# A change to a kernel

A Trainium2 kernel in raw Bass. Each change is traced through the code before it is run; then its result is given, and at the end why.

## The inputs

The reference program's inputs, by name, type and shape:

~~~text
L0_attn_x: float32 [32, 256, 128]
L0_attn_wq: float32 [128, 1024]
L0_attn_wk_down: float32 [128, 64]
L0_attn_wv_down: float32 [128, 64]
L0_attn_wk_up: float32 [32, 128]
L0_attn_wv_up: float32 [32, 128]
L0_attn_wo: float32 [1024, 128]
L0_ffn_g1: float32 [128]
L0_ffn_be1: float32 [128]
L0_ffn_mix_w: float32 [128, 128]
L0_ffn_mix_b: float32 [128]
L0_ffn_g2: float32 [128]
L0_ffn_be2: float32 [128]
L0_ffn_router_w: float32 [128, 8]
L0_ffn_w1: float32 [8, 128, 512]
L0_ffn_b1: float32 [8, 512]
L0_ffn_w2: float32 [8, 512, 128]
L0_ffn_b2: float32 [8, 128]
~~~

## The kernel

This version passes the check below. Parts that the changes do not touch are left out, as marked.

~~~python
from contextlib import ExitStack
import concourse.bass as bass
from concourse import mybir
F32 = mybir.dt.float32
I32 = mybir.dt.int32
U32 = mybir.dt.uint32
F32R = mybir.dt.float32r
BF16 = mybir.dt.bfloat16
ALU = mybir.AluOpType
ACT = mybir.ActivationFunctionType
AX = mybir.AxisListType
P = 128
# ... lines 13 to 15 left out
HEADS = 8
GROUPS = 2
REP = HEADS // GROUPS
LAT = 32
EXPERTS = 8
BLOCK = 2 * P
# ... lines 22 to 24 left out
class Item:
    def __init__(self, group, off, count, size=4):
        self.group, self.off, self.count, self.size = group, off, count, size
        self.parity, self.slot = off % 2, off % 4
    def shift(self, d):
        return Item(self.group, self.off + d, self.count, self.size)
    def pair_shift(self, d):
        return Item(self.group, self.off // 2 + d, self.count // 2, self.size // 2)
    def exists(self):
        return not isinstance(self.group, int) or 0 <= self.size * self.group + self.off < self.count
    def n(self, per, k=0):
        return self.group * (self.size * per) + (self.off * per + k) if per else k
    def uses(self, per=16, ring=2):
        return self.group * (self.size // ring * per) + (self.off // ring + 1) * per
def wait(eng, sem, value):
    if not isinstance(value, int) or value > 0:
        eng.wait_ge(sem, value)
# ... lines 42 to 45 left out
def in_fours(eng, count, step, before=1, after=1, first=1):
    for i in range(-before, 4 * first):
        step(Item(0, i, count))
    if first < count // 4 - 1:
        with eng.Fori(first, count // 4 - 1) as j:
            for off in range(4):
                step(Item(j, off, count))
    for i in range(count - 4, count + after):
        step(Item(0, i, count))
def build(nc, x, wq, wk_down, wv_down, wk_up, wv_up, wo, g1, be1, mix_w, mix_b, g2, be2, router_w, w1, b1, w2, b2, out):
    NB, T, D = x.shape
    F = w1.shape[2]
    FT = F // P
    QT = T // P
    assert D == P and QT == 2 and NB % 8 == 0 and FT == 4
    TILES = NB * QT
    SCALE = float(P) ** -0.5
    HB = HEADS
    x_t = x.rearrange("b (t p) d -> b p t d", p=P)
    pair_t = out.rearrange("b t d -> (b t) d").rearrange("(n t p) d -> n p t d", n=NB // 2, p=P)
    TOKENS = NB * T
    REGION = TOKENS + BLOCK
    BLOCKS = 2 * TOKENS // BLOCK + EXPERTS
    SPARE = EXPERTS * REGION
    assert BLOCKS % 4 == 0
    queue_d = nc.dram_tensor("queue_scratch", [SPARE + EXPERTS * BLOCK, ROW], F32).ap()
# ... lines 72 to 78 stand in the diff
            return ctx.enter_context(nc.semaphore(name))
        bank = [ctx.enter_context(nc.psum_tensor(f"bank{i}", [P, 512], F32)) for i in range(8)]
        SC, PT, YL, PA, PC = bank[0:2], bank[2], bank[3], bank[4:6], bank[6:8]
        ident = sb("ident", [P, P])
        ident_bf = sb("ident_bf", [P, P], BF16)
# ... lines 84 to 97 stand in the diff
        wkv_lo = sb("wkv_lo", [P, GROUPS, 4, LAT], F32R)
        wvo = sb("wvo", [P, GROUPS, P])
        vecT = sb("vecT", [P, 36])
        mix_sb = sb("mix_sb", [P, P])
        mixb_bc = sb("mixb_bc", [P, P])
        m1 = sb("m1", [P, P])
        c1 = sb("c1", [P, P])
        rw_sb = sb("rw_sb", [P, EXPERTS])
# ... lines 106 to 112 stand in the diff
        ones_bf = sb("ones_bf", [P, P], BF16)
        pad_rows = sb("pad_rows", [P, 2, ROW])
# ... lines 115 to 120 stand in the diff
        xT_lo = sb("xT_lo", [P, T], F32R, part=attention)
        qs = sb("qs", [P, 2, HEADS, T], F32R, part=attention)
        ks = sb("ks", [P, 2, GROUPS, T], F32R, part=attention)
        vT = sb("vT", [P, GROUPS, T], part=attention)
        v_sb = sb("v_sb", [P, 2, QT, GROUPS, LAT], part=attention)
        negm = sb("negm", [P, 2, QT, HEADS], part=attention)
# ... lines 127 to 134 stand in the diff
        st1 = sb("st1", [P, QT, 6], part=attention)
        mv1 = sb("mv1", [P, QT, 2], part=attention)
        ve1 = sb("ve1", [P, QT], part=attention)
        r1 = sb("r1", [P, QT], part=attention)
        u1 = sb("u1", [P, 3, QT], part=attention)
        rr1 = sb("rr1", [P, QT], part=attention)
# ... lines 141 to 176 left out
        steps_of = sb("steps_of", [P, TOKENS // BLOCK], part=attention)
        block_no = sb("block_no", [P, BLOCKS], part=attention)
        region = sb("region", [P, EXPERTS], part=attention)
        amount = sb("amount", [P, EXPERTS], part=attention)
        filled = sb("filled", [P, EXPERTS, TOKENS // BLOCK], part=attention)
# ... lines 182 to 184 left out
        past = sb("past", [P, BLOCKS, EXPERTS], part=attention)
        past_n = sb("past_n", [P, BLOCKS, EXPERTS], part=attention)
        block_expert = sb("block_expert", [P, BLOCKS], part=attention)
        block_start = sb("block_start", [P, BLOCKS], part=attention)
        block_row = sb("block_row", [P, BLOCKS], part=attention)
# ... lines 190 to 197 stand in the diff
        gate_b = sb("gate_b", [P, 2, 2])
        dest = sb("dest", [P, 4, 2], U32)
        yb = sb("yb", [P, 4, 2, D])
        yv = sb("yv", [P, 2, 2, RT, D])
        acc1 = sb("acc1", [P, RT, D])
# ... lines 203 to 205 left out
        ve3 = sb("ve3", [P, RT])
        r3 = sb("r3", [P, 2, RT])
        mr3 = sb("mr3", [P, RT])
        nb3 = sb("nb3", [P, 2, RT])
        o_sb = sb("o_sb", [P, 2, RT, D])
# ... lines 211 to 218 stand in the diff
        xb_in = [S[f"xb_in{i}"] for i in range(4)]
        y_sent = [S[f"y_sent{i}"] for i in range(4)]
        yv_in = [S["yv_in0"], S["yv_in1"]]
        o_out = [S["o_out0"], S["o_out1"]]
        w_in = [S[f"w_in{i}"] for i in range(5)]
        const_ready, set_pe, set_act, set_dve = (S[n] for n in "const_ready set_pe set_act set_dve".split())
        s1_pe, s1_act, s1_dve = S["s1_pe"], S["s1_act"], S["s1_dve"]
        sc_done, max_done, exp_done, pt_done, pv_done = (S[n] for n in "sc_done max_done exp_done pt_done pv_done".split())
        pt_act, pt_dve = S["pt_act"], S["pt_dve"]
        a_pe, a_act, a_dve, a_pool = (S[n] for n in "a_pe a_act a_dve a_pool".split())
        b_pe, b_act, b_dve, b_pool = (S[n] for n in "b_pe b_act b_dve b_pool".split())
        r_pe, r_act, r_dve, r_pool = (S[n] for n in "r_pe r_act r_dve r_pool".split())
# ... lines 231 to 237 stand in the diff
        S1 = 7
        A_PE, A_ACT, A_DVE, A_POOL = 3, 2, 7, 9
        B_PE, B_ACT, B_DVE, B_POOL = 3, 2, 9, 4
        R_DVE = 30
# ... lines 242 to 248 stand in the diff
            if h in ACT_HEADS:
                wait(eng, pt_act, b.n(NA, sum(k <= h for k in ACT_HEADS)))
            else:
                wait(eng, pt_dve, b.n(ND, sum(k <= h and k not in ACT_HEADS for k in range(HEADS))))
        def lag(b, h, d):
            return b.shift((h - d) // HEADS), (h - d) % HEADS
        block = ctx.enter_context(nc.Block())
        @block.sync
        def _(sp):
            sp.dma_start(wq_sb[:], wq.rearrange("d (h k) -> d h k", h=HEADS)).then_inc(w_in[0], 16)
            sp.dma_start(up_sb[:, 0, :], wk_up).then_inc(w_in[0], 16)
            sp.dma_start(up_sb[:, 1, :], wv_up).then_inc(w_in[0], 16)
            sp.dma_start(wkv_sb[:, 0], wk_down.rearrange("d (g l) -> d g l", g=GROUPS)).then_inc(w_in[0], 16)
            sp.dma_start(wkv_sb[:, 1], wv_down.rearrange("d (g l) -> d g l", g=GROUPS)).then_inc(w_in[0], 16)
            sp.dma_start(wo_sb[:], wo.rearrange("(h k) d -> k h d", h=HEADS)).then_inc(w_in[1], 16)
            sp.dma_start(vec_sb[0:32, :], b1.rearrange("e (f p) -> (e f) p", p=P)).then_inc(w_in[2], 16)
            for n, v in enumerate((g1, be1, g2, be2)):
                sp.dma_start(vec_sb[32 + n:33 + n, :], v.rearrange("(a d) -> a d", a=1)).then_inc(w_in[2], 16)
# ... lines 267 to 275 stand in the diff
                    wait(sp, s1_pe, c.n(S1, 1 - 2 * S1))
                    sp.dma_start(xq[:, p], x_t[dyn(c)]).then_inc(xq_in[p], 16)
                c, p = i, i.parity
# ... lines 279 to 284 stand in the diff
            for n in range(EXPERTS):
                sp.dma_start(queue_d[SPARE + n * BLOCK:SPARE + (n + 1) * BLOCK, :].rearrange("(m p) d -> p m d", p=P),
                             pad_rows[:]).then_inc(pads_sent, 16)
            in_fours(sp, NB, step, **LAG)
            sp.wait_ge(plan_dve, 1)
            for e in range(EXPERTS):
                end = sp.value_load(pads_i[0:1, e:e + 1], min_val=0, max_val=SPARE - BLOCK)
                sp.dma_start(queue_d[bass.ds(end, BLOCK), :].rearrange("(m p) d -> p m d", p=P),
                             pad_rows[:]).then_inc(pads_sent, 16)
            sp.wait_ge(pads_sent, 2 * EXPERTS * 16)
            for p in range(2):
                sp.wait_ge(queued[p], QUEUED * NB // 4)
            sp.wait_ge(plan_dve, PLAN)
            def step(i):
                c, p = i, i.slot
                if c.exists():
                    row = sp.value_load(rows_i[0:1, bass.ds(c.n(1), 1)], min_val=0, max_val=SPARE + (EXPERTS - 1) * BLOCK)
                    wait_apart(sp, t_done, c.n(1, -3), S["apart_sp"])
                    wait_apart(sp, dest_done, c.n(5, -15), S["apart_sp"])
# ... lines 304 to 306 left out
            for p in range(4):
                sp.wait_ge(y_sent[p], 32 * BLOCKS // 4)
            def step(i):
                c, p = i.shift(1), i.shift(1).parity
                if c.exists():
                    wait(sp, fin_dve, c.n(FIN, 2 - 2 * FIN))
                    for k in range(2):
                        sp.dma_start(yv[:, p, k], y_t[c.n(1)][:, k]).then_inc(yv_in[p], 16)
                c, p = i.shift(-1), i.shift(-1).parity
                if c.exists():
                    wait(sp, fin_act, c.n(RT, RT))
                    sp.dma_start(pair_t[c.n(1)], o_sb[:, p]).then_inc(o_out[p], 16)
            in_fours(sp, NB // 2, step, before=2, after=1)
            for p in range(2):
                sp.wait_ge(o_out[p], 16 * NB // 4)
        @block.gpsimd
        def _(pool):
# ... lines 324 to 352 left out
            def wait(eng, sem, value):
                wait_apart(eng, sem, value, S["apart_pool"])
            def fetch(q):
# ... lines 356 to 363 left out
                pool.tensor_copy(stage[:, q.parity], rows_all[:, bass.ds(q.n(RT), RT), :]).then_inc(r_pool, 1)
# ... lines 365 to 375 left out
            def step(i):
# ... lines 377 to 381 left out
                if c.exists():
                    wait(pool, b_dve, c.n(B_DVE, 6))
                    pool.tensor_scalar(ve2[:], mv2[:, :, 1], EPS, None, ALU.add, ALU.bypass).then_inc(b_pool, 1)
                    wait(pool, b_pool, c.n(B_POOL, 1))
                    pool.tensor_tensor(r2[:], ve2[:], half_neg[:, 0:QT], ALU.pow).then_inc(b_pool, 1)
                    pool.tensor_tensor(x12[:, bass.ds(c.n(QT), QT), :], x1[:], x2[:], ALU.add).then_inc(b_pool, 1)
                    wait(pool, b_dve, c.n(B_DVE, 8))
                    pool.tensor_copy(rows_all[:, bass.ds(c.n(QT), QT), 0:D], z2[:]).then_inc(b_pool, 1)
                enqueue(q, range(0, 3) if even else range(6, 8))
                c = i.shift(-1)
                if c.exists():
                    wait(pool, a_dve, c.n(A_DVE, 7))
                    pool.tensor_scalar(ve1[:], mv1[:, :, 1], EPS, None, ALU.add, ALU.bypass).then_inc(a_pool, 1)
# ... lines 395 to 397 left out
                    pool.tensor_tensor(x1[:], a_sb[:], mv1[:, :, 0].unsqueeze(2).broadcast_to([P, QT, D]),
                                       ALU.subtract).then_inc(a_pool, 1)
                    wait(pool, a_pool, c.n(A_POOL, 3))
                    pool.tensor_tensor(x1[:], x1[:], r1[:].unsqueeze(2).broadcast_to([P, QT, D]),
                                       ALU.mult).then_inc(a_pool, 1)
                    wait(pool, a_pool, c.n(A_POOL, 4))
                    pool.tensor_tensor(x1c[:], x1[:], c1[:].unsqueeze(1).broadcast_to([P, QT, D]),
                                       ALU.add).then_inc(a_pool, 1)
                    pool.tensor_tensor(u1[:, 0], mv1[:, :, 1], r1[:], ALU.mult).then_inc(a_pool, 1)
                    wait(pool, a_pool, c.n(A_POOL, 6))
                    pool.tensor_tensor(u1[:, 1], u1[:, 0], r1[:], ALU.mult).then_inc(a_pool, 1)
                    wait(pool, a_pool, c.n(A_POOL, 7))
                    pool.tensor_scalar(u1[:, 2], u1[:, 1], EPS, None, ALU.add, ALU.bypass).then_inc(a_pool, 1)
# ... lines 411 to 415 left out
            def step(i):
                c, p = i, i.slot
                if c.exists():
                    wait(pool, y_scaled, c.n(2, 2))
                    wait(pool, dest_done, c.n(5, 5))
# ... lines 421 to 426 left out
            def step(i):
                c, p = i, i.parity
                if c.exists():
                    wait(pool, fin_dve, c.n(FIN, FIN))
                    wait(pool, fin_act, c.n(RT, -RT))
                    pool.tensor_scalar(ve3[:], mv3[:, p, :, 1], EPS, None, ALU.add, ALU.bypass).then_inc(fin_pool, 1)
                    wait(pool, fin_pool, c.n(4, 1))
                    pool.tensor_tensor(r3[:, p], ve3[:], half_neg[:], ALU.pow).then_inc(fin_pool, 1)
                    wait(pool, fin_pool, c.n(4, 2))
                    pool.tensor_tensor(mr3[:], mv3[:, p, :, 0], r3[:, p], ALU.mult).then_inc(fin_pool, 1)
                    wait(pool, fin_pool, c.n(4, 3))
                    pool.tensor_scalar(nb3[:, p], mr3[:], -1.0, None, ALU.mult, ALU.bypass).then_inc(fin_pool, 1)
            in_fours(pool, NB // 2, step, before=0, after=0)
        @block.tensor
        def _(pe):
            mm = nc.tensor.matmul
            tr = nc.tensor.transpose
            pe.wait_ge(w_in[0], 80)
            pe.wait_ge(const_ready, CONSTS)
            for n in range(2):
                ins = tr(bank[0][:, n * LAT:(n + 1) * LAT], up_sb[:, n, :], ident[0:LAT, 0:LAT])
            ins.then_inc(set_pe, 1)
            for h in range(HEADS):
                ins = tr(bank[1 + h // 4][:, (h % 4) * P:(h % 4 + 1) * P], wq_sb[:, h, :], ident[:])
            ins.then_inc(set_pe, 1)
            pe.wait_ge(w_in[2], 16 * 8)
            tr(bank[3][:, 0:36], vec_sb[:], ident[0:36, 0:36]).then_inc(set_pe, 1)
            pe.wait_ge(set_act, 2)
            for h in range(HEADS):
                ins = mm(bank[4][:, h * LAT:(h + 1) * LAT], wqT[:, h, :], upT[:, 0, :], start=True, stop=True)
            ins.then_inc(set_pe, 1)
            pe.wait_ge(w_in[1], 16)
            for h in range(HEADS):
                g, r = divmod(h, REP)
                ins = mm(bank[5][LAT * r:LAT * (r + 1), g * P:(g + 1) * P], upT[:, 1, :], wo_sb[:, h, :],
                         start=True, stop=True)
            ins.then_inc(set_pe, 1)
# ... lines 464 to 475 stand in the diff
                g, p, bk = h // REP, b.parity, SC[h % 2]
                if h == 0:
                    wait(pe, s1_dve, b.n(S1, 2))
                if h % 2 == 0:
                    wait(pe, s1_act, b.n(S1, 4 + h // 2))
                    wait(pe, s1_dve, b.n(S1, 3 + h // 2))
                wait(pe, exp_done, b.n(HB, h - 1))
                for t in range(QT):
                    mm(bk[:, t * T:(t + 1) * T], qs[0:96, p, h, t * P:(t + 1) * P], ks[0:96, p, g, :],
                       start=True, stop=False, skip_group_check=True)
                    ins = mm(bk[:, t * T + t * P:t * T + (t + 1) * P], ident_bf[:], mask_bf[:],
                             start=False, stop=True, skip_group_check=True)
                ins.then_inc(sc_done, 1)
            def transpose_probs(b, h):
                wait(pe, exp_done, b.n(HB, h + 1))
                copied(pe, *lag(b, h, 1))
                for n in range(3):
                    ins = tr(PT[:, n * P:(n + 1) * P], probs[:, h % 4, n * P:(n + 1) * P], ident[:])
                ins.then_inc(pt_done, 1)
            def values(b, h):
# ... lines 496 to 498 left out
                if h == 0:
                    wait(pe, s1_dve, b.n(S1, 7))
# ... lines 501 to 507 left out
            def s1(c, slot):
# ... lines 509 to 512 left out
                wait(pe, s1_dve, c.n(S1, k - 1))
# ... lines 514 to 517 left out
                elif k == 6:
                    wait_apart(pe, s1_act, c.n(S1, 3), S["apart_pe"])
                    for t in range(QT):
                        for g in range(GROUPS):
                            o = (t * GROUPS + g) * LAT
                            ins = tr(pa[:, o:o + LAT], vT[96:128, g, t * P:(t + 1) * P], ident[96:128, 96:128])
                else:
                    hi, lo = (wkv_hi, wkv_lo) if k == 1 else (wq_hi, wq_lo)
                    rows = 4 * LAT if k == 1 else 3 * LAT
                    if k == 3:
                        wait(pe, s1_act, c.n(S1, 3))
                    wait(pe, s1_dve, c.n(S1, 1))
                    for n in range(2):
                        j = n if k == 1 else 2 * (k - 2) + n
                        o = pa[0:rows, n * T:(n + 1) * T]
                        w_hi, w_lo = (w[:, j].rearrange("p r l -> p (r l)") for w in (hi, lo))
                        mm(o, w_hi, xT_hi[:], start=True, stop=False)
# ... lines 535 to 540 stand in the diff
                    for t in range(QT):
                        ins = tr(PC[0][:, t * P:(t + 1) * P], x1[:, t], ident[:])
                    ins.then_inc(a_pe, 1)
            def after(b, slot):
                c = b.shift(-1)
                if c.exists() and slot == 1:
# ... lines 547 to 553 left out
                if c.exists() and slot == 4:
                    wait(pe, a_dve, c.n(A_DVE, 2))
                    for t in range(QT):
                        for g in range(GROUPS):
                            ins = mm(PC[0][:, t * P:(t + 1) * P], ylT[:, g, t * P:(t + 1) * P], wvo[:, g, :],
# ... lines 559 to 568 left out
                if q.exists() and b.parity == 1 and slot == 3:
                    wait(pe, r_dve, q.n(R_DVE, 17))
                    wait(pe, b_dve, b.shift(-2).n(B_DVE, 2) if b.shift(-2).exists() else 0)
# ... lines 572 to 574 left out
                    mm(PC[1][:, n:2 * n], ones_bf[:], hot, start=True, stop=True).then_inc(r_pe, 1)
# ... lines 576 to 583 left out
                if c.exists() and slot == 6:
                    wait(pe, b_act, c.n(B_ACT, 2))
                    for t in range(QT):
                        ins = mm(PC[1][:, t * EXPERTS:(t + 1) * EXPERTS], z2T[:, t * P:(t + 1) * P], rg[:],
                                 start=True, stop=True)
                    ins.then_inc(b_pe, 1)
            def step(b):
                for h in range(HEADS):
# ... lines 592 to 595 left out
                    if bb.exists():
                        values(bb, hh)
                    s1(b.shift(1), h)
                    after(b, h)
                    bb, hh = lag(b, h, 2)
                    if bb.exists():
# ... lines 602 to 608 stand in the diff
                return eng.value_load(experts_i[0:1, bass.ds(c.n(1), 1)], min_val=0, max_val=EXPERTS - 1)
# ... lines 610 to 633 stand in the diff
                    for f in range(FT):
                        ins = mm(bank[4 + p][:, m * P:(m + 1) * P], hT[:, p, f, m * P:(m + 1) * P],
                                 w2_sb[:, bass.ds(e, 1), f, :].rearrange("p e d -> p (e d)"),
# ... lines 637 to 649 stand in the diff
            act.wait_ge(set_pe, 1)
            cp(upT[:].rearrange("p n l -> p (n l)"), bank[0][:, 0:2 * LAT]).then_inc(set_act, 1)
            act.wait_ge(set_pe, 2)
            cp(wqT[:, 0:4].rearrange("p h k -> p (h k)"), bank[1][:])
            cp(wqT[:, 4:8].rearrange("p h k -> p (h k)"), bank[2][:]).then_inc(set_act, 1)
            act.wait_ge(set_pe, 5)
            cp(wvo[:].rearrange("p g k -> p (g k)"), bank[5][:, 0:2 * P]).then_inc(set_act, 1)
            act.wait_ge(set_dve, SET_DVE)
            def exps(b, h):
# ... lines 659 to 661 left out
                for t in range(QT):
                    ins = nc.scalar.activation(probs[:, h % 4, t * P:(t + 1 + t) * P], bk[:, t * T:t * T + (t + 1) * P],
                                               ACT.Exp, bias=negm[:, p, t, h:h + 1], accum_out=sums[:, p, t, h:h + 1])
                ins.then_inc(exp_done, 1)
            def copy_probs(b, h):
                if h in ACT_HEADS:
                    wait(act, pt_done, b.n(HB, h + 1))
                    wait(act, pv_done, b.n(HB, h - 3))
                    cp(probsT[:, h % 4, :], PT[:, 0:3 * P]).then_inc(pt_act, 1)
            def s1(c, slot):
# ... lines 672 to 677 left out
                wait(act, s1_pe, c.n(S1, k + 1))
                if k == 0:
                    cp(xT_hi[:], pa[:, 0:T]).then_inc(s1_act, 1)
                elif k == 1:
                    cp(ks[0:96, p].rearrange("p g t -> p (g t)"), pa[0:96, :]).then_inc(s1_act, 1)
                else:
                    j = 2 * (k - 2)
                    cp(qs[0:96, p, j:j + 2].rearrange("p h t -> p (h t)"), pa[0:96, :]).then_inc(s1_act, 1)
            def s1_v(c, slot):
                if c.exists() and slot == PROJECT_SLOTS[1]:
                    pa = PA[(c.parity + 1) % 2]
                    cp(vT[96:128].rearrange("p g t -> p (g t)"), pa[96:128, :]).then_inc(s1_act, 1)
            def after(b, slot):
                c = b.shift(-2)
                if c.exists() and slot == 0:
                    wait(act, a_pe, c.n(A_PE, 3))
                    cp(x1T[:], PC[0][:, 0:T]).then_inc(b_act, 1)
                c = b.shift(-1)
                if c.exists() and slot == 0:
                    wait(act, a_dve, c.n(A_DVE, 1))
                    cp(recb[:], recips[:].unsqueeze(3).broadcast_to([P, QT, HEADS, LAT])).then_inc(a_act, 1)
                if c.exists() and slot == 2:
                    wait(act, a_pe, c.n(A_PE, 1))
                    cp(rs_sb[:].rearrange("p g t -> p (g t)"), PC[0][:, :]).then_inc(a_act, 1)
                c = b.shift(-2)
                if c.exists() and slot == 5:
                    wait(act, b_pe, c.n(B_PE, 2))
                    cp(z2T[:], PC[1][:, 0:T]).then_inc(b_act, 1)
# ... lines 706 to 709 left out
            def step(b):
                for h in range(HEADS):
                    bb, hh = lag(b, h, 1)
                    s1(bb.shift(1), hh)
                    b3, h3 = lag(b, h, 3)
                    if b3.exists():
                        copy_probs(b3, h3)
                    if b.exists():
                        exps(b, h)
# ... lines 719 to 730 stand in the diff
                        if f % 2 == 0:
                            wait(act, up_done, c.n(2, f // 2 + 1))
                        if f == 0:
# ... lines 734 to 741 stand in the diff
                    wait(act, fin_pool, c.n(4, 4))
                    wait(act, o_out[p], c.uses() - 16)
                    for t in range(RT):
                        nc.scalar.activation(o_sb[:, p, t], acc[:, p, t], ACT.Identity, bias=nb3[:, p, t:t + 1],
                                             scale=r3[:, p, t:t + 1]).then_inc(fin_act, 1)
            in_fours(act, NB // 2, step, before=0, after=0)
        @block.vector
        def _(dve):
            v = nc.vector
            links = [0]
            def link(ins):
                links[0] += 1
                ins.then_inc(set_dve, 1)
                dve.wait_ge(set_dve, links[0])
            dve.wait_ge(const_ready, CONSTS)
            dve.wait_ge(set_pe, 3)
            link(v.tensor_copy(vecT[:], bank[3][:, 0:36]))
            link(v.tensor_tensor(mix_sb[:], mix_sb[:], ident[:], ALU.add))
            link(v.tensor_scalar(m1[:], mix_sb[:], vecT[:, 32:33], None, ALU.mult))
            link(v.tensor_scalar(rg[:], rw_sb[:], vecT[:, 34:35], None, ALU.mult))
            link(v.memset(bcol[:], 1.0))
            link(v.tensor_scalar(bcol[:, 0, :], bcol[:, 0, :], vecT[:, 33:34], None, ALU.mult))
            link(v.tensor_scalar(bcol[:, 1, :], bcol[:, 1, :], vecT[:, 35:36], None, ALU.mult))
            link(v.tensor_copy(wkv_hi[:, :, 0:3, :], wkv_sb[:, 0].unsqueeze(2).broadcast_to([P, GROUPS, 3, LAT])))
            v.tensor_copy(wkv_hi[:, :, 3, :], wkv_sb[:, 1])
            link(v.tensor_tensor(wkv_lo[:, :, 0:3, :], wkv_sb[:, 0].unsqueeze(2).broadcast_to([P, GROUPS, 3, LAT]),
                                 wkv_hi[:, :, 0:3, :], ALU.subtract))
            link(v.tensor_tensor(wkv_lo[:, :, 3, :], wkv_sb[:, 1], wkv_hi[:, :, 3, :], ALU.subtract))
            dve.wait_ge(set_pe, 4)
            link(v.tensor_scalar(absq[:].rearrange("p h l -> p (h l)"), bank[4][:, 0:HEADS * LAT], SCALE, None, ALU.mult))
            link(v.tensor_copy(wq_hi[:], absq[:].unsqueeze(2).broadcast_to([P, HEADS, 3, LAT])))
            link(v.tensor_tensor(wq_lo[:], absq[:].unsqueeze(2).broadcast_to([P, HEADS, 3, LAT]), wq_hi[:], ALU.subtract))
# ... lines 774 to 783 stand in the diff
            def maxes(b, h):
                p, bk = b.parity, SC[h % 2]
                wait(dve, sc_done, b.n(HB, h + 1))
                for t in range(QT):
                    ins = v.tensor_reduce(negm[:, p, t, h:h + 1], bk[:, t * T:t * T + (t + 1) * P], axis=AX.X,
                                          op=ALU.max, negate=True)
                ins.then_inc(max_done, 1)
            def copy_probs(b, h):
                if h not in ACT_HEADS:
                    wait(dve, pt_done, b.n(HB, h + 1))
                    wait(dve, pv_done, b.n(HB, h - 3))
                    v.tensor_copy(probsT[:, h % 4, :], PT[:, 0:3 * P]).then_inc(pt_dve, 1)
            def s1(c, slot):
# ... lines 797 to 799 left out
                p, pa = c.parity, PA[(c.parity + k) % 2]
                if k == 0:
                    wait(dve, s1_act, c.n(S1, 1))
                    ins = v.tensor_tensor(xT_lo[:], pa[:, 0:T], xT_hi[:], ALU.subtract)
                elif k == 1:
                    wait(dve, s1_act, c.n(S1, 2))
                    low = ks[64:96, p].rearrange("p g t -> p (g t)")
                    ins = v.tensor_tensor(low, pa[64:96, :], low, ALU.subtract)
                elif k == 6:
                    wait(dve, s1_pe, c.n(S1, 7))
                    ins = v.tensor_copy(v_sb[:, p].rearrange("p t g l -> p (t g l)"), pa[:, 0:QT * GROUPS * LAT])
                else:
                    wait(dve, s1_act, c.n(S1, k + 2))
                    j = 2 * (k - 2)
                    low = qs[32:64, p, j:j + 2].rearrange("p h t -> p (h t)")
                    ins = v.tensor_tensor(low, pa[32:64, :], low, ALU.subtract)
                ins.then_inc(s1_dve, 1)
            def latents(b, slot):
                c = b.shift(-1)
                if c.exists() and slot == 3:
                    wait(dve, a_act, c.n(A_ACT, 2))
                    wait(dve, pv_done, c.n(HB, HEADS))
                    v.tensor_tensor(ylT[:].rearrange("p g t -> p (g t)"), YL[:, :],
                                    rs_sb[:].rearrange("p g t -> p (g t)"), ALU.mult).then_inc(a_dve, 1)
            def stats(src, st, mv, done, value, between=lambda: None):
# ... lines 825 to 829 left out
                wait_apart(dve, done, value(2), S["apart_dve"])
                for t in range(QT):
                    v.bn_aggr(mv[:, t], st[:, t]).then_inc(done, 1)
            def after(b, slot, between):
                c = b.shift(-1)
                if c.exists() and slot == 0:
                    wait(dve, exp_done, c.n(HB, HEADS))
                    v.reciprocal(recips[:], sums[:, c.parity]).then_inc(a_dve, 1)
                if c.exists() and slot == 5:
                    wait(dve, a_pe, c.n(A_PE, 2))
                    wait(dve, xr_in[c.parity], c.uses())
                    v.tensor_tensor(a_sb[:], PC[0][:, 0:T].rearrange("p (t d) -> p t d", t=QT), xr[:, c.parity],
                                    ALU.add).then_inc(a_dve, 1)
                    stats(a_sb, st1, mv1, a_dve, lambda k: c.n(A_DVE, 3 + k), between)
                c = b.shift(-2)
                if c.exists() and slot == 2:
# ... lines 846 to 848 left out
                    for t in range(QT):
                        v.scalar_tensor_tensor(x2[:, t], PC[1][:, t * P:(t + 1) * P], rr1[:, t:t + 1], x1c[:, t],
                                               ALU.mult, ALU.add).then_inc(b_dve, 1)
                    stats(x2, st2, mv2, b_dve, lambda k: c.n(B_DVE, 2 + k), between)
                if c.exists() and slot == 3:
                    wait(dve, b_pool, c.n(B_POOL, 2))
                    for t in range(QT):
                        v.tensor_scalar(z2[:, t], x2[:, t], mv2[:, t, 0:1], r2[:, t:t + 1],
                                        ALU.subtract, ALU.mult).then_inc(b_dve, 1)
                if c.exists() and slot == 7:
                    wait(dve, b_pe, c.n(B_PE, 3))
                    v.tensor_tensor(logits[:, c.parity],
                                    PC[1][:, 0:QT * EXPERTS].rearrange("p (t e) -> p t e", t=QT),
                                    rb[:].unsqueeze(1).broadcast_to([P, QT, EXPERTS]), ALU.add).then_inc(b_dve, 1)
# ... lines 863 to 904 left out
            def route(b, k):
# ... lines 906 to 909 left out
                if k == 0:
                    wait(dve, b_dve, b.shift(-4 - b.parity).shift(1).n(B_DVE, B_DVE))
# ... lines 912 to 919 left out
            def step(b):
# ... lines 921 to 944 left out
            def plan(ins):
                planned[0] += 1
                ins.then_inc(plan_dve, 1)
                dve.wait_ge(plan_dve, planned[0])
            dve.wait_ge(r_dve, R_DVE * NB // 2)
            plan(v.tensor_copy(pads_i[:], base[0:1, :]))
            plan(v.scalar_tensor_tensor(amount[:], region[:], -1.0, base[:], ALU.mult, ALU.add))
            many = [P, EXPERTS, TOKENS // BLOCK]
            plan(v.tensor_tensor(filled[:], amount[:].unsqueeze(2).broadcast_to(many),
                                 steps_of[:].unsqueeze(1).broadcast_to(many), ALU.is_gt))
            plan(v.tensor_reduce(n_blocks[:], filled[:], axis=AX.X, op=ALU.add))
            plan(v.tensor_tensor_scan(ends[:], ones8[:], n_blocks[:], 0.0, ALU.mult, ALU.add))
            many = [P, BLOCKS, EXPERTS]
            plan(v.tensor_tensor(past[:], block_no[:].unsqueeze(2).broadcast_to(many),
                                 ends[:].unsqueeze(1).broadcast_to(many), ALU.is_ge))
            plan(v.tensor_tensor(past_n[:], past[:], n_blocks[:].unsqueeze(1).broadcast_to(many), ALU.mult))
            plan(v.tensor_reduce(block_expert[:], past[:], axis=AX.X, op=ALU.add))
            plan(v.tensor_reduce(block_start[:], past_n[:], axis=AX.X, op=ALU.add))
            plan(v.tensor_tensor(block_row[:], block_no[:], block_start[:], ALU.subtract))
            plan(v.tensor_scalar(block_row[:], block_row[:], float(BLOCK), None, ALU.mult))
            plan(v.scalar_tensor_tensor(block_row[:], block_expert[:], float(REGION), block_row[:], ALU.mult, ALU.add))
            plan(v.tensor_copy(rows_i[:], block_row[0:1, :]))
# ... lines 967 to 983 stand in the diff
                    wait(dve, xb_in[p], c.uses(ring=4))
                    wait(dve, dest_done, c.n(5))
                    v.tensor_scalar(other[:], first, expert, float(TOKENS), ALU.not_equal, ALU.mult).then_inc(dest_done, 1)
                    v.scalar_tensor_tensor(gate_if[:, 0], first, expert, xb[:, p, :, D + 2],
                                           ALU.is_equal, ALU.mult).then_inc(dest_done, 1)
                    v.scalar_tensor_tensor(gate_if[:, 1], first, expert, xb[:, p, :, D + 3],
                                           ALU.not_equal, ALU.mult).then_inc(dest_done, 1)
                    wait(dve, dest_done, c.n(5, 3))
# ... lines 992 to 997 stand in the diff
                    wait(dve, down_done, c.n(1, 1))
                    wait(dve, y_sent[c.slot], c.uses(32, ring=4) - 32)
                    v.tensor_tensor(yb[:, c.slot],
                                    bank[4 + p][:, 0:2 * D].rearrange("p (m d) -> p m d", m=2),
                                    b2_bc[:, bass.ds(e, 1), :].broadcast_to([P, 2, D]),
                                    ALU.add).then_inc(y_read, 1)
                    wait(dve, y_read, c.n(1, 1))
# ... lines 1005 to 1011 stand in the diff
                    return
                wait(dve, yv_in[p], c.uses(32))
                wait(dve, fin_dve, c.n(FIN, -1))
                v.tensor_tensor(acc1[:], yv[:, p, 0], x12[:, bass.ds(c.n(RT), RT), :], ALU.add).then_inc(fin_dve, 1)
                wait(dve, fin_act, c.n(RT, -RT))
                wait(dve, fin_dve, c.n(FIN, 1))
                v.tensor_tensor(acc[:, p], acc1[:], yv[:, p, 1], ALU.add).then_inc(fin_dve, 1)
                wait(dve, fin_dve, c.n(FIN, 2))
                for t in range(RT):
                    v.bn_stats(st3[:, t], acc[:, p, t]).then_inc(fin_dve, 1)
                wait_apart(dve, fin_dve, c.n(FIN, 2 + RT), S["apart_dve"])
                for t in range(RT):
                    v.bn_aggr(mv3[:, p, t], st3[:, t]).then_inc(fin_dve, 1)
            in_fours(dve, NB // 2, step, before=0, after=0)
# ... lines 1026 to 1043 left out
~~~

## The check

Each version is built for the chip and then run in the instruction-level simulator with its race detector on. The run must end, and the outputs must be finite and agree with the reference within bounds. A version can fail by a data race, a semaphore race, a deadlock, NaN or inf, wrong values, a read of memory that it has not written, or a refusal by the build. The simulator fills memory that was never written with NaN and refuses most reads of bytes that still belong to an earlier tile.

## Change 1, to the kernel above

~~~diff
--- before.py
+++ after.py
@@ -72,7 +72,7 @@
     y_d = nc.dram_tensor("y_scratch", [2 * TOKENS, D], F32).ap()
     y_t = y_d.rearrange("(k n t p) d -> n p k t d", k=2, n=NB // 2, p=P)
     with ExitStack() as ctx:
-        stay, attention = ctx.enter_context(ExitStack()), ExitStack()
+        stay, attention, setup = ctx.enter_context(ExitStack()), ExitStack(), ExitStack()
         def sb(name, shape, dt=F32, part=None):
             return (part or stay).enter_context(nc.sbuf_tensor(name, shape, dt))
         def sem(name):
@@ -84,14 +84,10 @@
         mask_bf = sb("mask_bf", [P, P], BF16)
         half_neg = sb("half_neg", [P, 2 * QT])
         iota_down = sb("iota_down", [P, EXPERTS])
-        wq_sb = sb("wq_sb", [P, HEADS, P])
-        wo_sb = sb("wo_sb", [P, HEADS, P])
         wkv_sb = sb("wkv_sb", [P, 2, GROUPS, LAT])
         up_sb = sb("up_sb", [LAT, 2, P])
         vec_sb = sb("vec_sb", [36, P])
         upT = sb("upT", [P, 2, LAT])
-        wqT = sb("wqT", [P, HEADS, P])
-        absq = sb("absq", [P, HEADS, LAT])
         wq_hi = sb("wq_hi", [P, HEADS, 3, LAT], F32R)
         wq_lo = sb("wq_lo", [P, HEADS, 3, LAT], F32R)
         wkv_hi = sb("wkv_hi", [P, GROUPS, 4, LAT], F32R)
@@ -106,7 +102,9 @@
         rg = sb("rg", [P, EXPERTS])
         rb = sb("rb", [P, EXPERTS])
         bcol = sb("bcol", [P, 2, P])
-        w1_sb = sb("w1_sb", [P, EXPERTS, F + FT])
+        w1_sb = sb("w1_sb", [P, EXPERTS, F])
+        w1_hi = sb("w1_hi", [P, EXPERTS, F], F32R)
+        b1_sb = sb("b1_sb", [P, EXPERTS, FT])
         w2_sb = sb("w2_sb", [P, EXPERTS, FT, D])
         b2_bc = sb("b2_bc", [P, EXPERTS, D])
         earlier = sb("earlier", [P, P], BF16)
@@ -115,6 +113,13 @@
         x12 = sb("x12", [P, TILES, D])
         rows_i = sb("rows_i", [1, BLOCKS], I32)
         experts_i = sb("experts_i", [1, BLOCKS], I32)
+        wq_sb = sb("wq_sb", [P, HEADS, P], part=setup)
+        wo_sb = sb("wo_sb", [P, HEADS, P], part=setup)
+        wqT = sb("wqT", [P, HEADS, P], part=setup)
+        absq = sb("absq", [P, HEADS, LAT], part=setup)
+        setup.close()
+        probs = sb("probs", [P, 4, 3 * P], part=attention)
+        probsT = sb("probsT", [P, 4, 3 * P], part=attention)
         xq = sb("xq", [P, 2, QT, D], part=attention)
         xr = sb("xr", [P, 2, QT, D], part=attention)
         xT_hi = sb("xT_hi", [P, T], F32R, part=attention)
@@ -127,8 +132,6 @@
         sums = sb("sums", [P, 2, QT, HEADS], part=attention)
         recips = sb("recips", [P, QT, HEADS], part=attention)
         recb = sb("recb", [P, QT, HEADS, LAT], part=attention)
-        probs = sb("probs", [P, 4, 3 * P], part=attention)
-        probsT = sb("probsT", [P, 4, 3 * P], part=attention)
         rs_sb = sb("rs_sb", [P, GROUPS, T], part=attention)
         ylT = sb("ylT", [P, GROUPS, T], part=attention)
         a_sb = sb("a_sb", [P, QT, D], part=attention)
@@ -190,8 +193,10 @@
         pads_i = sb("pads_i", [1, EXPERTS], I32, part=attention)
         attention.close()
         xb = sb("xb", [P, 4, 2, ROW])
-        zT = sb("zT", [P, 2, BLOCK])
-        w1_cur = sb("w1_cur", [P, 2, F + FT])
+        zT_hi = sb("zT_hi", [P, 2, BLOCK], F32R)
+        w1_cur = sb("w1_cur", [P, 2, 2, F], F32R)
+        b1_cur = sb("b1_cur", [P, 2, FT])
+        zT_lo = sb("zT_lo", [P, 2, BLOCK], F32R)
         hT = sb("hT", [P, 2, FT, BLOCK])
         other = sb("other", [P, 2])
         gate_if = sb("gate_if", [P, 2, 2])
@@ -211,8 +216,10 @@
         names = ("w_in0 w_in1 w_in2 w_in3 w_in4 const_ready set_pe set_act set_dve xq_in0 xq_in1 xr_in0 xr_in1 "
                  "s1_pe s1_act s1_dve sc_done max_done exp_done pt_done pt_act pt_dve pv_done "
                  "a_pe a_act a_dve a_pool b_pe b_act b_dve b_pool r_pe r_act r_dve r_pool queued0 queued1 pads_sent "
-                 "plan_dve apart_pool apart_pe apart_dve apart_sp xb_in0 xb_in1 xb_in2 xb_in3 t_done zt_done w1_moved up_done silu_done "
-                 "down_done y_read y_scaled dest_done y_sent0 y_sent1 y_sent2 y_sent3 yv_in0 yv_in1 fin_dve fin_pool fin_act o_out0 o_out1").split()
+                 "plan_dve fold_pe fold_act fold_dve apart_pool apart_pe apart_dve apart_sp "
+                 "xb_in0 xb_in1 xb_in2 xb_in3 t_done zt_done zt_lo_done w1_moved w1_hi_moved up_done silu_done "
+                 "down_done y_read y_scaled dest_done y_sent0 y_sent1 y_sent2 y_sent3 "
+                 "yv_in0 yv_in1 fin_dve fin_pool fin_act o_out0 o_out1").split()
         S = {n: sem(n) for n in names}
         xq_in = [S["xq_in0"], S["xq_in1"]]
         xr_in = [S["xr_in0"], S["xr_in1"]]
@@ -231,7 +238,8 @@
         queued, pads_sent, plan_dve = [S["queued0"], S["queued1"]], S["pads_sent"], S["plan_dve"]
         t_done, zt_done, w1_moved, up_done = (S[n] for n in "t_done zt_done w1_moved up_done".split())
         silu_done, down_done, y_read, dest_done = (S[n] for n in "silu_done down_done y_read dest_done".split())
-        y_scaled = S["y_scaled"]
+        y_scaled, zt_lo_done, w1_hi_moved = S["y_scaled"], S["zt_lo_done"], S["w1_hi_moved"]
+        fold_pe, fold_act, fold_dve = S["fold_pe"], S["fold_act"], S["fold_dve"]
         fin_dve, fin_pool, fin_act = (S[n] for n in "fin_dve fin_pool fin_act".split())
         NA = len(ACT_HEADS)
         ND = HEADS - NA
@@ -242,7 +250,7 @@
         FIN = 2 + 2 * RT
         QUEUED = 16 * 2 * RT
         PLAN = 15
-        SET_DVE = 17
+        SET_DVE = 16
         CONSTS = 19
         LAG = dict(after=6, first=2)
         def copied(eng, b, h):
@@ -267,9 +275,6 @@
             sp.dma_start(mix_sb[:], mix_w).then_inc(w_in[2], 16)
             sp.dma_start(mixb_bc[:], mix_b.partition_broadcast(P)).then_inc(w_in[2], 16)
             sp.dma_start(rw_sb[:], router_w).then_inc(w_in[2], 16)
-            sp.dma_start(w1_sb[:, :, 0:F], w1.rearrange("e d f -> d e f")).then_inc(w_in[3], 16)
-            sp.dma_start(w2_sb[:], w2.rearrange("e (f p) d -> p e f d", p=P)).then_inc(w_in[4], 16)
-            sp.dma_start(b2_bc[:], b2.partition_broadcast(P)).then_inc(w_in[4], 16)
             def step(i):
                 c, p = i.shift(1), i.shift(1).parity
                 if c.exists():
@@ -279,6 +284,10 @@
                 if c.exists():
                     wait(sp, a_dve, c.n(A_DVE, 3 - 2 * A_DVE))
                     sp.dma_start(xr[:, p], x_t[dyn(c)]).then_inc(xr_in[p], 16)
+                if isinstance(i.group, int) and i.off == 2:
+                    sp.dma_start(w1_sb[:], w1.rearrange("e d f -> d e f")).then_inc(w_in[3], 16)
+                    sp.dma_start(w2_sb[:], w2.rearrange("e (f p) d -> p e f d", p=P)).then_inc(w_in[4], 16)
+                    sp.dma_start(b2_bc[:], b2.partition_broadcast(P)).then_inc(w_in[4], 16)
             def dyn(c):
                 return c.n(1)
             sp.wait_ge(const_ready, CONSTS)
@@ -464,12 +473,6 @@
             pe.wait_ge(set_dve, 8)
             mm(bank[6][:, 0:P], bcol[:, 0, :], mix_sb[:], start=True, stop=True)
             mm(bank[6][:, P:P + EXPERTS], bcol[:, 1, :], rw_sb[:], start=True, stop=True).then_inc(set_pe, 1)
-            pe.wait_ge(w_in[3], 16)
-            for e in range(EXPERTS):
-                for f in range(FT):
-                    ins = mm(bank[7][:, e * FT + f:e * FT + f + 1], w1_sb[:, e, f * P:(f + 1) * P], vecT[:, 35:36],
-                             start=True, stop=True)
-            ins.then_inc(set_pe, 1)
             pe.wait_ge(set_act, 3)
             pe.wait_ge(set_dve, SET_DVE)
             def scores(b, h):
@@ -535,6 +538,16 @@
                         mm(o, w_hi, xT_lo[:], start=False, stop=False)
                         ins = mm(o, w_lo, xT_hi[:], start=False, stop=True)
                 ins.then_inc(s1_pe, 1)
+            def fold_b1(part):
+                if part == 0:
+                    pe.wait_ge(w_in[3], 16)
+                    pe.wait_ge(s1_act, S1 * NB)
+                    pe.wait_ge(s1_dve, S1 * NB)
+                for k in range(2 * part, min(2 * part + 2, EXPERTS * FT)):
+                    e, f = divmod(k, FT)
+                    ins = mm(PA[0][:, k:k + 1], w1_sb[:, e, f * P:(f + 1) * P], vecT[:, 35:36], start=True, stop=True)
+                    if k == EXPERTS * FT - 1:
+                        ins.then_inc(fold_pe, 1)
             def x1_to_columns(c):
                 if c.exists():
                     wait(pe, a_pool, c.n(A_POOL, 4))
@@ -602,7 +615,10 @@
                         transpose_probs(bb, hh)
                     if h == 7:
                         x1_to_columns(b.shift(-1))
+                    if isinstance(b.group, int) and b.off >= NB:
+                        fold_b1((b.off - NB) * HEADS + h)
             in_fours(pe, NB, step, **LAG)
+            pe.wait_ge(fold_dve, EXPERTS + 1)
             pe.wait_ge(w_in[4], 32)
             pe.wait_ge(plan_dve, PLAN)
             def expert_of(eng, c):
@@ -610,24 +626,26 @@
             def rows_to_columns(c):
                 p = c.parity
                 wait(pe, xb_in[c.slot], c.uses(ring=4))
-                wait(pe, zt_done, c.n(1, -1))
+                wait(pe, zt_lo_done, c.n(1, -1))
                 for m in range(2):
                     ins = tr(bank[6 + p][:, m * P:(m + 1) * P], xb[:, c.slot, m, 0:D], ident[:])
                 ins.then_inc(t_done, 1)
             def up(c):
                 p = c.parity
-                wait(pe, zt_done, c.n(1, 1))
-                wait(pe, w1_moved, c.n(1, 1))
+                wait(pe, w1_hi_moved, c.n(1, 1))
+                wait(pe, zt_lo_done, c.n(1, 1))
                 for f in range(FT):
                     if f % 2 == 0:
                         wait(pe, silu_done, c.n(FT, f + 2 - 2 * FT))
-                    ins = mm(bank[2 * p + f // 2][:, (f % 2) * BLOCK:(f % 2 + 1) * BLOCK], w1_cur[:, p, f * P:(f + 1) * P],
-                             zT[:, p], start=True, stop=True)
+                    o = bank[2 * p + f // 2][:, (f % 2) * BLOCK:(f % 2 + 1) * BLOCK]
+                    hi, lo = (w1_cur[:, p, n, f * P:(f + 1) * P] for n in range(2))
+                    mm(o, hi, zT_hi[:, p], start=True, stop=False)
+                    mm(o, hi, zT_lo[:, p], start=False, stop=False)
+                    ins = mm(o, lo, zT_hi[:, p], start=False, stop=True)
                     if f % 2:
                         ins.then_inc(up_done, 1)
-            def down(c):
+            def down(c, e):
                 p = c.parity
-                e = expert_of(pe, c)
                 wait(pe, silu_done, c.n(FT, FT))
                 wait(pe, y_read, c.n(1, -1))
                 for m in range(2):
@@ -637,13 +655,15 @@
                                  start=f == 0, stop=f == FT - 1)
                 ins.then_inc(down_done, 1)
             def step(i):
-                if i.shift(1).exists():
-                    rows_to_columns(i.shift(1))
+                before = i.shift(-1)
+                e = expert_of(pe, before) if before.exists() else None
                 if i.exists():
                     up(i)
-                if i.shift(-1).exists():
-                    down(i.shift(-1))
-            in_fours(pe, BLOCKS, step, before=1, after=1)
+                if i.shift(2).exists():
+                    rows_to_columns(i.shift(2))
+                if before.exists():
+                    down(before, e)
+            in_fours(pe, BLOCKS, step, before=2, after=1)
         @block.scalar
         def _(act):
             cp = nc.scalar.copy
@@ -719,12 +739,13 @@
                     s1_v(bb.shift(1), hh)
                     after(b, h)
             in_fours(act, NB, step, **LAG)
+            act.wait_ge(w_in[3], 16)
+            for e in range(EXPERTS):
+                nc.scalar.activation(w1_hi[:, e], w1_sb[:, e], ACT.Copy, scale=vecT[:, 34:35]).then_inc(fold_act, 1)
+            act.wait_ge(fold_act, EXPERTS)
+            act.wait_ge(fold_dve, EXPERTS + 1)
+            act.wait_ge(plan_dve, PLAN)
             def step(i):
-                c, p = i.shift(1), i.shift(1).parity
-                if c.exists():
-                    wait(act, t_done, c.n(1, 1))
-                    wait(act, up_done, c.n(2, -2))
-                    cp(zT[:, p], bank[6 + p][:, 0:BLOCK]).then_inc(zt_done, 1)
                 c, p = i, i.parity
                 if c.exists():
                     for f in range(FT):
@@ -734,8 +755,15 @@
                             wait(act, down_done, c.n(1, -1))
                         nc.scalar.activation(hT[:, p, f, :],
                                              bank[2 * p + f // 2][:, (f % 2) * BLOCK:(f % 2 + 1) * BLOCK],
-                                             ACT.Silu, bias=w1_cur[:, p, F + f:F + f + 1]).then_inc(silu_done, 1)
-            in_fours(act, BLOCKS, step, before=1, after=0)
+                                             ACT.Silu, bias=b1_cur[:, p, f:f + 1]).then_inc(silu_done, 1)
+                c, p = i.shift(2), i.shift(2).parity
+                if c.exists():
+                    e = act.value_load(experts_i[0:1, bass.ds(c.n(1), 1)], min_val=0, max_val=EXPERTS - 1)
+                    wait(act, t_done, c.n(1, 1))
+                    wait(act, up_done, c.n(2, -2))
+                    cp(zT_hi[:, p], bank[6 + p][:, 0:BLOCK]).then_inc(zt_done, 1)
+                    cp(w1_cur[:, p, 0], w1_hi[:, bass.ds(e, 1), :].rearrange("p e f -> p (e f)")).then_inc(w1_hi_moved, 1)
+            in_fours(act, BLOCKS, step, before=2, after=0)
             def step(i):
                 c, p = i, i.parity
                 if c.exists():
@@ -774,10 +802,6 @@
             dve.wait_ge(set_pe, 6)
             v.tensor_tensor(c1[:], bank[6][:, 0:P], mixb_bc[:], ALU.add)
             link(v.tensor_copy(rb[:], bank[6][:, P:P + EXPERTS]))
-            dve.wait_ge(set_pe, 7)
-            v.tensor_tensor(w1_sb[:, :, F:F + FT], bank[7][:, 0:32].rearrange("p (e f) -> p e f", f=FT),
-                            vecT[:, 0:32].rearrange("p (e f) -> p e f", f=FT), ALU.add)
-            link(v.tensor_scalar(w1_sb[:, :, 0:F], w1_sb[:, :, 0:F], vecT[:, 34:35], None, ALU.mult))
             link(v.memset(keep[:, :, 0:1], 0.0))
             link(v.tensor_copy(base[:], region[:]))
             assert links[0] == SET_DVE, links[0]
@@ -967,17 +991,18 @@
             plan(v.tensor_scalar(block_expert[:], block_expert[:], float(EXPERTS - 1), None, ALU.min))
             plan(v.tensor_copy(experts_i[:], block_expert[0:1, :]))
             assert planned[0] == PLAN
+            dve.wait_ge(fold_pe, 1)
+            dve.wait_ge(fold_act, EXPERTS)
+            v.tensor_tensor(b1_sb[:], PA[0][:, 0:EXPERTS * FT].rearrange("p (e f) -> p e f", f=FT),
+                            vecT[:, 0:32].rearrange("p (e f) -> p e f", f=FT), ALU.add).then_inc(fold_dve, 1)
+            for e in range(EXPERTS):
+                v.scalar_tensor_tensor(w1_sb[:, e], w1_sb[:, e], vecT[:, 34:35], w1_hi[:, e],
+                                       ALU.mult, ALU.subtract).then_inc(fold_dve, 1)
+            dve.wait_ge(fold_dve, EXPERTS + 1)
             dve.wait_ge(w_in[4], 32)
             def expert_of(c):
                 return dve.value_load(experts_i[0:1, bass.ds(c.n(1), 1)], min_val=0, max_val=EXPERTS - 1)
             def step(i):
-                c, p = i.shift(1), i.shift(1).parity
-                if c.exists():
-                    e = expert_of(c)
-                    wait(dve, up_done, c.n(2, -2))
-                    wait(dve, silu_done, c.n(FT, -FT))
-                    v.tensor_copy(w1_cur[:, p], w1_sb[:, bass.ds(e, 1), :].rearrange("p e f -> p (e f)")
-                                  ).then_inc(w1_moved, 1)
                 c, p = i, i.slot
                 if c.exists():
                     first, expert = xb[:, p, :, D + 1], block_expert[:, bass.ds(c.n(1), 1)]
@@ -992,6 +1017,18 @@
                     wait(dve, y_sent[p], c.uses(32, ring=4) - 32)
                     v.tensor_tensor(dest[:, p], other[:], xb[:, p, :, D], ALU.add).then_inc(dest_done, 1)
                     v.tensor_tensor(gate_b[:, c.parity], gate_if[:, 0], gate_if[:, 1], ALU.add).then_inc(dest_done, 1)
+                c, p = i.shift(2), i.shift(2).parity
+                if c.exists():
+                    e = expert_of(c)
+                    wait(dve, up_done, c.n(2, -2))
+                    wait(dve, silu_done, c.n(FT, -FT))
+                    v.tensor_copy(w1_cur[:, p, 1], w1_sb[:, bass.ds(e, 1), :].rearrange("p e f -> p (e f)")
+                                  ).then_inc(w1_moved, 1)
+                    v.tensor_copy(b1_cur[:, p], b1_sb[:, bass.ds(e, 1), :].rearrange("p e f -> p (e f)")
+                                  ).then_inc(w1_moved, 1)
+                    wait(dve, zt_done, c.n(1, 1))
+                    v.tensor_tensor(zT_lo[:, p], bank[6 + p][:, 0:BLOCK], zT_hi[:, p], ALU.subtract
+                                    ).then_inc(zt_lo_done, 1)
                 c, p = i.shift(-1), i.shift(-1).parity
                 if c.exists():
                     e = expert_of(c)
@@ -1005,7 +1042,7 @@
                     for m in range(2):
                         v.tensor_scalar(yb[:, c.slot, m], yb[:, c.slot, m], gate_b[:, p, m:m + 1], None,
                                         ALU.mult).then_inc(y_scaled, 1)
-            in_fours(dve, BLOCKS, step, before=1, after=1)
+            in_fours(dve, BLOCKS, step, before=2, after=1)
             def step(i):
                 c, p = i, i.parity
                 if not c.exists():
~~~

### Trace

1. The diff in order.
 - A third stack `setup` is created.
 - `wq_sb`, `wo_sb`, `wqT`, `absq` leave the permanent area. `w1_sb` loses its FT columns; `w1_hi` (F32R) and `b1_sb` are new.
 - The four weights are allocated under `setup` after `experts_i`, then `setup.close()`, then `probs`, `probsT`, `xq`, `xr` and so on.
 - The tail area gets `zT_hi`, `zT_lo`, a two-part F32R `w1_cur` and `b1_cur`.
 - New semaphores: fold_pe/act/dve, zt_lo_done, w1_hi_moved. SET_DVE goes from 17 to 16.
 - SP issues the w1/w2/b2 DMAs at `i.off == 2`.
 - PE: the b1 fold moves to PA[0] in tail steps; `up` takes three matmuls; `rows_to_columns` runs two ahead.
 - ACT: builds `w1_hi`, writes `zT_hi` and w1_cur[:, p, 0].
 - DVE: `b1_sb`, low w1 part, `zT_lo`, w1_cur[:, p, 1].

2. SET_DVE. Links now: vecT 1, mix 2, m1 3, rg 4, memset 5, bcol 6 and 7, wkv_hi 8, wkv_lo 9 and 10, absq 11, wq_hi 12, wq_lo 13, rb 14, keep 15, base 16. This agrees with 16. set_pe ends at 6, and nobody waits for 7 any more.

3. Setup bytes, per partition, from base B where `setup` starts. wq_sb: 8*128*4 = 4096, B+0..4096. wo_sb: B+4096..8192. wqT: B+8192..12288. absq: 8*32*4 = 1024, B+12288..13312. After close the stack is back at B. probs: 4*384*4 = 6144, B+0..6144. probsT: B+6144..12288. xq: 2*2*128*4 = 2048, B+12288..14336. Thus xq[:, 0] is B+12288..13312, exactly absq. xr starts at B+14336 and touches nothing of setup. All sizes are multiples of 32 bytes, so padding does not separate them.

4. Do `probs` and `probsT` meet setup data still in use? Their printed writers are ACT exps, after `act.wait_ge(set_dve, SET_DVE)`, and probsT copies that follow PE probability transposes. wq_sb was last read before set_pe 2 and wqT before set_pe 4. wo_sb was read before set_pe 5, and ACT waits `set_pe` 5 and set_dve 16 itself. These overlays are closed.

5. Is the xq[:, 0] load ordered against absq? SP does its weight DMAs, then `sp.wait_ge(const_ready, CONSTS)`, the pad DMAs, and `in_fours(sp, NB, step, **LAG)`. First trip i = -1: c.off = 0, exists. `wait(sp, s1_pe, c.n(S1, 1 - 2 * S1))` gives 0*7 + 1 - 14 = -13, and `wait` skips values not above 0. The DMA into xq[:, 0] therefore starts with only const_ready >= 19 behind it.

6. On the other side DVE writes absq at link 11, after `dve.wait_ge(set_pe, 4)`, and reads it at links 12 and 13. set_pe 4 needs PE's upT and wqT products, and PE starts only after the same `const_ready`. DVE also waits for that value first. Could const_ready itself be late enough to cover absq? No: PE and DVE both wait for the full 19 before any setup work, so a const_ready that depended on absq would be a cycle. No printed SP line waits on set_dve or set_pe before trip -1. No DVE wait on xq_in stands before absq either. So DMA write against DVE write, and DMA write against DVE reads, are unordered.

7. What does the consumer see? PE transposes xq after set_dve 16, hence after absq was written. If the DMA lands first, batch 0 holds absq numbers; if between links 11 and 13, wq_hi/wq_lo are spoiled. The Trainium skill's "DMA: Bandwidth & Descriptors" page says a completion semaphore is the ordering an author has for dependent transfers, and DMAs run on their own engines, so nothing implicit orders this pair.

8. Delayed w1 load. `i.off == 2` with an int group occurs once, in the first part range(-1, 8). The consumers, `fold_b1` and ACT, wait `w_in[3]` 16; DVE, PE wait `w_in[4]` 32. Closed.

9. fold_b1: offs NB..NB+5 give parts 0..47; parts 0..15 cover k = 0..31, with the increment at k = 31. PA[0] is bank 4; its earlier readers are covered by s1_act and s1_dve at 7*NB. DVE reads it after fold_pe 1, and expert work starts after fold_dve 9. The low-part rewrite of w1_sb waits both fold_pe 1 and fold_act 8. Closed.

10. Expert pipeline, step i = 5. PE up(5) waits w1_hi_moved 6 and zt_lo_done 6, both made in step 3 for c = 5. rows_to_columns(7) waits zt_lo_done 7, the read of block 6 in step 4, so bank 7 is free of block 5. ACT for c = 7 waits up_done 12, which up(5) gives, after its own silu(5). DVE for c = 7 waits silu 24, then zt_done 8. down(4) follows, and DVE's c = 4 waits down_done 5. First trip i = -2: waits for c = 0 are non-positive or come from rows_to_columns(0). Last: BLOCKS with down(BLOCKS-1). No cycle.

11. Operands: F32R hi/lo pairs are written by ACT and DVE under F32R names; both matmul operands are F32R. w1_hi adds 16384 bytes, while 13312 leave the permanent area and the tail reuses the attention space; the total cannot be formed.

12. Weighing: the expert hand-offs close. The absq/xq[:, 0] pair shares all 1024 bytes with no wait on either side on any schedule. A race report comes before any comparison; the damaged values would only be its consequence. The forecast is a data race.

Verdict before the run: it fails with a data race (chance of passing: 6 in 100).

### Result

The version failed with a data race.

~~~text
RaceCondition: Single-core race (core 0)
WRITE(absq) without proper synchronization with prior op WRITE(xq) that updates xq_in0 to 16, but this WRITE only waited on xq_in0 >= 0. The prior op is SDMA packets on HWDGE queue of SP (qSPDynamicHW) engines 0,1,2,3,4,5,6,7,8,9,10,11,12,13,14,15 (#22 on engine 0).
Prior Instruction I-75 :  SP DMACopy out=[dt.float32@xq_set:[[512, 128], [128, 2], [1, 128]]] in=[dt.float32@in_L0_attn_x_set:[[128, 128], [16384, 2], [1, 128]]] queue=qSPDynamicHW mode=Copy oob_is_err=True cce_op=AluOpType.bypass single_packet=False ant_dge_precooked=True  update:S[xq_in0]+=16
Current Instruction I-7990 : DVE TensorScalarPtr wait:S[set_pe]>=4 out=[dt.float32@absq_set:[[256, 128], [1, 256]]] in=[dt.float32@bank4_set:[[512, 128], [1, 256]], 0.08838834764831845] op0=AluOpType.mult reverse0=False op1=AluOpType.bypass reverse1=False apply_transpose=False is_tensor_scalar_addr=False is_scalar_tensor_tensor=False is_tensor_tensor_scan=False negate_second_output=False  update:S[set_dve]++1
~~~

## Trying a fix

Steps 5 and 6 found it: I-75 is the trip -1 load into `xq`, which updates `xq_in0` to 16, and I-7990 is the DVE write of `absq` behind `set_pe` >= 4. SP must wait for `set_dve`, past link 13's last `absq` read, before its first step.

~~~diff
--- before.py
+++ after.py
@@ -295,4 +295,5 @@
                 sp.dma_start(queue_d[SPARE + n * BLOCK:SPARE + (n + 1) * BLOCK, :].rearrange("(m p) d -> p m d", p=P),
                              pad_rows[:]).then_inc(pads_sent, 16)
+            sp.wait_ge(set_dve, SET_DVE)
             in_fours(sp, NB, step, **LAG)
             sp.wait_ge(plan_dve, 1)
~~~

The wait for all 16 links orders the `absq` write and both reads before the first `xq` load. No cycle forms: every `w_in` transfer that setup needs is issued earlier, and the delayed `w1_sb` load feeds only `fold_b1` and later work. The total of 16 was recounted, and no bytes are added. The larger expert area and left-out lines may still hide a second fault, but the printed hand-offs close, so a pass is likely. Chance of passing: 85 in 100.

The patched version passed the check.

The run confirms that no race is left in the simulator; the patched version was not run on a chip. The patch cures the fault and keeps the overlay. It orders a little more than needed: `set_dve` 13 already covers the last `absq` read, and the wait also holds back the loads of `xq[:, 1]` and `xr`, which share no bytes with setup. Given up is the overlap of the first loads with setup. The printed lines show no other fault to mend.

## Why change 1 failed

The deciding rule, from the message and the skipped wait of step 5: an engine's access and a DMA write to the same bytes must be ordered by waits or an explicit drain, direct or through another engine. Either DVE waits for the DMA's full increment, or SP waits for DVE's last access before it issues the load. Both orders end the race, but only the second is right here: in the first, `absq` would overwrite the loaded rows before PE transposes them.

Before the change the same skipped wait was harmless, because `absq` was permanent and shared no byte with `xq`.

A chip could be harmed too: the Trainium skill's overview page says that unsynchronised concurrent access to the same memory is a real hazard. Which of the two kinds of damage in step 7 would occur there, if either, was not run.

The trace in hindsight. Steps 3, 5 and 6 decided it: the byte overlap, the wait value -13 and the missing wait between SP and DVE setup; all recount correctly.

Step 10 is false in two places. It says rows_to_columns(7) "waits zt_lo_done 7, the read of block 6 in step 4". The code has `c.n(1, -1)` = 6, the read of block 5, made in step 3; bank 7 is still free. It also says the first waits "are non-positive or come from rows_to_columns(0)". PE waits `xb_in` 16 from a DMA, and DVE waits `zt_done` 1 from ACT's copy.

The patched version keeps the whole setup overlay, the delayed weight load, the fold and the expert pipeline. Its pass supports the closures in steps 4, 8 and 9, and step 10's finding of no cycle, for the simulator only.

To carry over. When setup buffers are given back to a stack and later tiles take their bytes, add up each offset, and for every overlapping pair check that the new tile's first writer, a prefetching DMA above all, is ordered after the old tile's last access, by its own wait, an explicit drain or through another engine's wait; a first-trip wait with a non-positive value orders nothing.
